# A change to a kernel

A Trainium2 kernel in raw Bass. Each change is traced through the code before it is run; then its result is given, and at the end why.

## The inputs

The reference program's inputs, by name, type and shape:

~~~text
L0_attn_x: float32 [4, 512, 512]
L0_attn_wq: float32 [512, 4096]
L0_attn_wk: float32 [512, 1024]
L0_attn_wv: float32 [512, 1024]
L0_attn_wo: float32 [4096, 512]
L0_ffn_weight: float32 [512, 512]
L0_ffn_scale_param: float32 [512]
L0_c: float32 [4, 512]
L0_wmod: float32 [512, 3072]
L1_attn_Wq: float32 [512, 512]
L1_attn_bq: float32 [512]
L1_attn_Wk: float32 [512, 512]
L1_attn_bk: float32 [512]
L1_attn_Wv: float32 [512, 512]
L1_attn_bv: float32 [512]
L1_attn_Wo: float32 [512, 512]
L1_attn_bo: float32 [512]
L1_ffn_route_w: float32 [8, 512]
L1_ffn_A: float32 [8, 16, 512]
L1_ffn_Bw: float32 [8, 512, 16]
L1_c: float32 [4, 512]
L1_wmod: float32 [512, 3072]
~~~

## The kernel

This version passes the check below. Parts that the changes do not touch are left out, as marked.

~~~python
from contextlib import ExitStack
import numpy as np
import concourse.bass as bass
from concourse import mybir
F32 = mybir.dt.float32
F32R = mybir.dt.float32r
BF16 = mybir.dt.bfloat16
I32 = mybir.dt.int32
ALU = mybir.AluOpType
ACT = mybir.ActivationFunctionType
AX = mybir.AxisListType
P = 128
B, T, D = 4, 512, 512
KT = D // P
HB = 2
NT = HB * T // P
TT = T // P
G, R0, HD = 8, 4, 128
H1, D1 = 32, 16
# ... lines 20 to 22 left out
MASKED = -1e30
MAGIC = 0x5F3759DF
LIMIT = 1000000.0
FIRST_SEM = 160
LANES = 32
def tables():
# ... lines 29 to 33 left out
    mid = (wave <= low) & (wave >= high)
# ... lines 35 to 39 left out
    mask = np.where(np.arange(P)[None, :] <= np.arange(P)[:, None], 0.0, MASKED)
# ... lines 41 to 44 left out
class Stage:
    def __init__(self, nc, name):
        self.nc, self.name, self.ctx, self.sems = nc, name, ExitStack(), []
    def __enter__(self):
        return self
    def sb(self, name, shape, dt=F32):
        return self.ctx.enter_context(self.nc.sbuf_tensor(f"{self.name}_{name}", shape, dt))
    def ps(self, name, shape):
        return self.ctx.enter_context(self.nc.psum_tensor(f"{self.name}_{name}", shape, F32))
    def sem(self, name):
        s = self.ctx.enter_context(self.nc.semaphore(f"{self.name}_{name}", num=FIRST_SEM + len(self.sems)))
        self.sems.append(s.num)
        return s
    def __exit__(self, *e):
        if e[0] is None:
            self.nc.all_engine_barrier(sems_to_clear=range(self.sems[0], self.sems[-1] + 1))
        return self.ctx.__exit__(*e)
class Held:
    pass
class SignWeights:
    def __init__(self, ctx, nc, a, sgn, half):
        self.a, self.sgn = a, sgn
        self.rs = ctx.enter_context(nc.sbuf_tensor(f"rs{half}", [P, D], F32))
    def sems(self, st):
        self.came = st.sem("came")
# ... lines 70 to 80 stand in the diff
        self.came = [st.sem(f"came{i}") for i in range(3)]
    def load(self, act):
        for i in range(3):
            act.dma_start(self.bias[:, i], self.a[("b1q", "b1k", "b1v")[i]]).then_inc(self.b_came, 16)
        for i in QKV_ORDER:
            act.dma_start(self.raw[:, i], self.a[("w1q", "w1k", "w1v")[i]].rearrange("(k p) n -> p k n", p=P)).then_inc(self.came[i], 16)
    def his(self, act):
        act.wait_ge(self.b_came, 48)
        for i in QKV_ORDER:
            act.wait_ge(self.came[i], 16)
            for k in range(KT):
                self.nc.scalar.copy(self.wh[:, i, k], self.raw[:, i, k]).then_inc(self.hi, 1)
    def lo_part(self, i, k):
        return self.nc.gpsimd.tensor_tensor(self.wl[:, i, k], self.raw[:, i, k], self.wh[:, i, k].bitcast(F32), ALU.subtract)
    def lo_of(self, pool, n):
        pool.wait_ge(self.hi, n + 1)
        self.lo_part(QKV_ORDER[n // KT], n % KT).then_inc(self.lo, 1)
class OutWeights:
    def __init__(self, ctx, nc, a, half):
        sb = lambda n, s, dt=F32: ctx.enter_context(nc.sbuf_tensor(f"{n}{half}", s, dt))
        self.a = a
        self.w = sb("out_w", [P, KT, D])
# ... lines 103 to 108 left out
class LoraWeights:
    def __init__(self, ctx, nc, a, half):
        sb = lambda n, s, dt=F32: ctx.enter_context(nc.sbuf_tensor(f"{n}{half}", s, dt))
        self.a = a
        self.NA = NE * R1 + NE
        self.wA, self.wB = sb("lora_wA", [P, KT, self.NA]), sb("lora_wB", [P, D])
# ... lines 115 to 122 left out
class OutGates:
    def __init__(self, ctx, nc, a, half):
        sb = lambda n, s, dt=F32: ctx.enter_context(nc.sbuf_tensor(f"{n}{half}", s, dt))
        self.a, self.half = a, half
        self.ga, self.gb = sb("out_ga", [P, HB, D]), sb("out_gb", [P, HB, D])
    def sems(self, st):
        self.came = st.sem("gates_came")
    def load(self, eng):
        for which, gate in ((2, self.ga), (3, self.gb)):
            for b in range(HB):
                eng.dma_start(gate[:, b, :], self.a["gates"][which, bass.ds(self.half * HB + b, 1), :].to_broadcast([P, D])
                              ).then_inc(self.came, 16)
    def landed(self, sp):
        sp.wait_ge(self.came, 16 * 2 * HB)
def load_gates(eng, held, a, which, half, sem):
# ... lines 138 to 143 stand in the diff
        QW = R0 * HD
        self.nc, self.a = nc, a
        self.raw_q, self.raw_kv, self.raw_o = shared[:, 0], sb("raw_kv", [P, 2, KT, HD]), shared[:, 1]
        self.qh, self.ql = sb("wqh", [P, KT, QW], F32R), sb("wql", [P, KT, QW], F32R)
        self.kvh, self.kvl = sb("wkvh", [P, 2, KT, HD], F32R), sb("wkvl", [P, 2, KT, HD], F32R)
        self.oh, self.ol = sb("woh", [P, R0, D], F32R), sb("wol", [P, R0, D], F32R)
    def load_qkv(self, eng, sem, g):
        QW = R0 * HD
        eng.dma_start(self.raw_q[:], self.a["wq"][:, bass.ds(g * QW, QW)].rearrange("(k p) n -> p k n", p=P)).then_inc(sem, 16)
        eng.dma_start(self.raw_kv[:], self.a["wkv"][:, :, bass.ds(g * HD, HD)].rearrange("w (k p) n -> p w k n", p=P)).then_inc(sem, 16)
    def load_o(self, eng, sem, g):
        QW = R0 * HD
        eng.dma_start(self.raw_o[:], self.a["wo"][bass.ds(g * QW, QW), :].rearrange("(h p) n -> p h n", p=P)).then_inc(sem, 16)
    def parts(self, what, i):
        if what == "q":
            s = slice(i * HD, (i + 1) * HD)
# ... lines 160 to 163 left out
    def split_hi(self, what, i):
        raw, hi, lo = self.parts(what, i)
        return self.nc.scalar.copy(hi, raw)
    def split_lo(self, what, i, engine=None):
        raw, hi, lo = self.parts(what, i)
        return (engine or self.nc.gpsimd).tensor_tensor(lo, raw, hi.bitcast(F32), ALU.subtract)
FIRST_PARTS = [("kv", 0), ("q", 0), ("kv", 1), ("q", 1), ("q", 2), ("q", 3)]
def stage_first(nc, held, a, half, weights):
    with Stage(nc, f"ln{half}") as st:
        x, y, hh, hl = held.x, held.y, held.hh, held.hl
        xn = st.sb("xn", [P, NT, D])
        hf = st.sb("hf", [P, HB * KT, T])
# ... lines 176 to 198 left out
        def load_x(eng, b):
            eng.dma_start(x[:, b * TT:(b + 1) * TT, :], a["x"][b * T:(b + 1) * T, :].rearrange("(j p) d -> p j d", p=P)).then_inc(x_in[b], 16)
        with nc.Block() as block:
            @block.sync
            def _(sp):
                if half == 0:
# ... lines 205 to 207 left out
                    for i in range(2):
                        sp.dma_start(wm[i][:], a["wmod0"][:, i * D:(i + 1) * D].rearrange("(k p) n -> p k n", p=P)).then_inc(wm_in[i], 16)
# ... lines 210 to 214 left out
            def _(pool):
                if half == 0:
                    nc.gpsimd.memset(held.silu[:], 0.0).then_inc(silu_clear, 1)
                if half:
                    pool.wait_ge(held.stored, 16 * NT)
# ... lines 220 to 224 left out
                for k in range(KT):
                    pool.wait_ge(act_hi, k + 1)
                    nc.gpsimd.tensor_tensor(hl[:, k, 0:T], hf[:, k, :], hh[:, k, 0:T].bitcast(F32), ALU.subtract).then_inc(pool_lo, 1)
                weight_los()
            @block.vector
            def _(dve):
# ... lines 231 to 271 left out
                else:
# ... lines 273 to 275 left out
                    for k in range(KT):
                        dve.wait_ge(scaled, k + 1)
                        nc.vector.tensor_copy(hh[:, k, 0:T], hf[:, k, :]).then_inc(act_hi, 1)
# ... lines 279 to 282 left out
                for k in range(KT):
                    if half:
                        dve.wait_ge(scaled, KT + k + 1)
                        nc.vector.tensor_copy(hh[:, k, T:2 * T], hf[:, KT + k, :]).then_inc(act_hi, 1)
# ... lines 287 to 320 left out
            def _(act):
# ... lines 322 to 336 left out
                if half == 0:
                    for i in range(2):
                        act.wait_ge(mod_full, i + 1)
                        nc.scalar.copy(kept[i][:], pM[i][:]).then_inc(mod_kept, 1)
                for b in range(HB):
# ... lines 342 to 344 left out
                    for k in range(KT):
                        i = b * KT + k
                        nc.scalar.activation(hf[:, i, :], pT[i][:], ACT.Identity,
                                             bias=held.modh[:, 0, 0, k, b:b + 1],
                                             scale=held.modh[:, 0, 1, k, b:b + 1]).then_inc(scaled, 1)
                    for k in range(KT if half == 0 else 0):
                        act.wait_ge(scaled, b * KT + k + 1)
                        nc.scalar.copy(hh[:, k, b * T:(b + 1) * T], hf[:, b * KT + k, :]).then_inc(act_hi, 1)
# ... lines 353 to 369 left out
NARROW = 192
# ... lines 371 to 375 left out
    at = [[] for _ in range(NH)]
# ... lines 377 to 390 left out
LATER = [(0, 2), (0, 5), (1, 2), (1, 5), (0, 3), (0, 4), (1, 0), (1, 1), (1, 3), (1, 4)]
# ... lines 392 to 394 left out
def stage_groups(nc, held, a, wts, half):
    QS = HD ** -0.5
    with Stage(nc, f"gqa{half}") as st:
# ... lines 398 to 436 left out
        later = LATER if half == 0 else []
# ... lines 438 to 470 left out
        with nc.Block() as block:
            @block.sync
            def _(sp):
# ... lines 474 to 486 left out
                for j, (l, c) in enumerate(later):
# ... lines 488 to 498 left out
                    if j == 6:
                        sp.wait_ge(gate_left, 1)
                        sp.dma_start(a["gates"].rearrange("g b (m p) -> (g b m) p", p=P), grow).then_inc(rows_out, 16)
# ... lines 502 to 512 left out
            def _(pe):
# ... lines 514 to 550 left out
                def scores(n):
                    u, r = n // R0, n % 2
                    q, k = PROJ.index(("Q", n)), PROJ.index(("K", u))
                    def part(i, parts):
                        s, c = S_AT[i]
                        t, wide = slice(i * P, (i + 1) * P), max((i + 1) * P, NARROW)
                        for m in parts:
                            qp, kp = ((qh, kh), (qh, kl), (ql, kh))[m]
# ... lines 559 to 570 left out
                    part(1, (2,)).then_inc(s_full, 1)
                    part(0, (2,))
                    part(2, (0, 1, 2)).then_inc(s_full, 1)
# ... lines 574 to 578 left out
                    part(3, (0, 1, 2)).then_inc(s_full, 1)
# ... lines 580 to 709 left out
                if later:
                    pe.wait_ge(chunk_left, len(later))
# ... lines 712 to 717 left out
            def _(act):
                def leave(e):
                    kind, i = PROJ[e]
                    act.wait_ge(proj_full, e + 1)
                    if kind == "V":
                        if i:
                            act.wait_ge(v_turned, i)
                        nc.scalar.copy(vt[:], bank[e][:]).then_inc(v_out, 1)
# ... lines 726 to 732 left out
                def value_his(u):
# ... lines 734 to 736 left out
                    nc.scalar.copy(vh[u % 2][:], pT[1][:]).then_inc(v_hi, 1)
                def exps(n):
                    r = n % 2
                    for s, tiles in enumerate(S_OF):
# ... lines 741 to 743 left out
                        for i in tiles:
                            p = prob[r][:, P_OFF[i]:P_OFF[i] + (i + 1) * P]
                            ins = nc.scalar.activation(p, p, ACT.Exp, scale=-1.0,
                                                       bias=nmax[r][:, i:i + 1], accum_out=den[r][:, i:i + 1])
                        ins.then_inc(exp_done, 1)
                def pt_his(n, ks):
                    for k in ks:
# ... lines 751 to 754 left out
                        nc.scalar.copy(pth[:, n % 2, c:c + w], pT[k % 2][:, 0:w]).then_inc(pt_hi, 1)
                def output_hi(p, part):
                    act.wait_ge(o_full, 2 * p + part + 1)
                    if p >= 2:
                        act.wait_ge(w_full, TT * (p - 1))
                    nc.scalar.copy(oh[p % 2][:, :, part * HALF_T:(part + 1) * HALF_T], (early, late)[part]).then_inc(o_hi, 1)
                def keep(j):
# ... lines 762 to 764 left out
                    nc.scalar.copy(kept[j % 2], pj[:]).then_inc(chunk_kept, 1)
# ... lines 766 to 821 left out
                if later:
                    act.wait_ge(chunk_left, 6)
                    act.wait_ge(chunk_full, len(later))
# ... lines 825 to 829 left out
            def _(dve):
# ... lines 831 to 872 left out
                def output_lo(p, part):
                    dve.wait_ge(o_hi, 2 * p + part + 1)
# ... lines 875 to 937 left out
                def sign_scale():
# ... lines 939 to 941 left out
                    nc.vector.tensor_scalar(row_scale[:], row_scale[:], 1.0 / D, 1e-8, ALU.mult, ALU.max).then_inc(scale_step, 1)
# ... lines 943 to 1010 left out
            def _(pool):
# ... lines 1012 to 1021 left out
                def rope_lo_part(e):
# ... lines 1023 to 1027 left out
                    hi, lo = (kh[i % 2], kl[i % 2]) if kind == "K" else (qh[i % 2], ql[i % 2])
                    nc.gpsimd.tensor_tensor(lo[:], full[r % 2][:], hi[:].bitcast(F32), ALU.subtract).then_inc(rope_lo, 1)
# ... lines 1030 to 1044 left out
                AHEAD = 0 if later else TT - 1
                for n in range(NH):
# ... lines 1047 to 1050 left out
                        rope_lo_part(e)
                    for what, i, group, user in SPLITS[n]:
                        done += 1
# ... lines 1054 to 1061 stand in the diff
        stats, mv = st.sb("stats", [P, 2, NT, 6]), st.sb("mv", [P, 2, NT, 2])
        var, half_var, rstd, step, shift = (st.sb(n, [P, 2, NT]) for n in ("var", "half_var", "rstd", "step", "shift"))
        clip = [st.sb(f"clip{i}", [P, D]) for i in range(2)]
        nan = [st.sb(f"nan{i}", [P, D], I32) for i in range(2)]
        zeros = held.mask[:, 0:P].rearrange("p (o x) -> p o x", o=1).to_broadcast([P, D // P, P])
        wild = [st.sb(f"wild{i}", [P, D], I32) for i in range(2)]
        pT = [st.ps(f"pT{k}", [P, T]) for k in range(KT)]
        pF = [st.ps(f"pF{i}", [P, D]) for i in range(4)]
# ... lines 1070 to 1077 left out
        signs.sems(st)
        qkv.sems(st)
        for loaded in later:
            loaded.sems(st)
        NEWTON = 3
        wh, wl, bias = qkv.wh, qkv.wl, qkv.bias
        flat = [sgn[:, i, :] for i in range(KT)]
        rest = [hf[1][:, i, :] for i in range(KT)]
# ... lines 1086 to 1098 stand in the diff
        def batch(i):
            return i % HB
        def item_bank(n):
            return pT[n % KT] if n < NI or n // KT == NI // KT + 1 else pF[n % KT]
        with nc.Block() as block:
            @block.sync
            def _(sp):
                signs.load(sp)
                qkv.load(sp)
                for loaded in later:
                    loaded.load(sp)
                sp.wait_ge(own_gated, 1)
                sp.wait_ge(gated, TT - 1)
# ... lines 1112 to 1118 stand in the diff
                        for d in range(4):
                            sp.dma_start(a["vp"][b, :, :, 4 * m + d].rearrange("r g x -> g r x"),
                                         src[32 * d:32 * d + 32].rearrange("p (r x) -> p r x", r=4)).then_inc(stored[n % NB], 16)
                    else:
                        sp.wait_ge(flipped, kq[n] + 1)
                        dst = a["kp" if w == 1 else "qp"][b, :, 4 * m:4 * m + 4].rearrange("j d l x -> (d l) j x")
# ... lines 1125 to 1132 stand in the diff
                    b = batch(i)
                    t = slice(b * T, (b + 1) * T)
                    for k in ks:
                        pool.wait_ge(h_hi, k + 1)
                        nc.gpsimd.tensor_tensor(hl[:, k, t], hf[0][:, k], hh[:, k, t].bitcast(F32), ALU.subtract).then_inc(h_lo, 1)
# ... lines 1138 to 1146 left out
                for n in range(KT):
                    qkv.lo_of(pool, n)
# ... lines 1149 to 1153 left out
                qkv.lo_of(pool, KT)
                qkv.lo_of(pool, KT + 1)
                apply_gate(TT + 3)
# ... lines 1157 to 1163 stand in the diff
                    nc.gpsimd.tensor_tensor(bg[b][:], bo, gates.ga[:, b], ALU.mult).then_inc(bias_gated, 1)
                for j in range(NT):
# ... lines 1166 to 1168 left out
            def _(dve):
# ... lines 1170 to 1205 left out
                def examine(j):
                    dve.wait_ge(full, j + 1)
                    if j == 0:
                        dve.wait_ge(signs.came, 16)
# ... lines 1210 to 1217 left out
                    nc.vector.copy_predicated(y[:, j].rearrange("p (o x) -> p o x", x=P), nan[j % 2][:].rearrange("p (o x) -> p o x", x=P), zeros).then_inc(put, 1)
# ... lines 1219 to 1235 left out
                def flip(n):
                    if n >= NB:
                        dve.wait_ge(stored[n % NB], stored_by[n - NB])
                    dve.wait_ge(left, n + 1)
                    nc.vector.transpose(rest[n % NB], flat[kq[n] % KT]).then_inc(flipped, 1)
                dve.wait_ge(qkv.b_came, 48)
                nc.vector.tensor_scalar(bias[:, 0], bias[:, 0], D1 ** -0.5, None, ALU.mult).then_inc(b_scaled, 1)
# ... lines 1243 to 1245 left out
                for k in range(KT):
                    dve.wait_ge(scaled, (LAST - 1) * KT + k + 1)
                    nc.vector.tensor_copy(hh[:, k, T:2 * T], hf[0][:, k]).then_inc(last_hi, 1)
                    dve.wait_ge(last_hi, k + 1)
                    nc.vector.tensor_tensor(hl[:, k, T:2 * T], hf[0][:, k], hh[:, k, T:2 * T].bitcast(F32), ALU.subtract).then_inc(last_lo, 1)
# ... lines 1251 to 1254 left out
            def _(pe):
# ... lines 1256 to 1280 left out
                def project(n):
# ... lines 1282 to 1289 left out
                    for k in range(KT):
                        if n % NI == 0:
                            pe.wait_ge((h_lo, last_lo)[b], k + 1)
                        if b == 0 and m == 0:
                            pe.wait_ge(qkv.lo, QKV_ORDER.index(w) * KT + k + 1)
# ... lines 1295 to 1308 left out
            def _(act):
                def features(i):
# ... lines 1311 to 1321 left out
                    for k in range(KT):
# ... lines 1323 to 1325 left out
                        nc.scalar.activation(hf[b if i < HB else 0][:, k], (pF if i == LAST else pT)[k][:], ACT.Identity, **by).then_inc(scaled, 1)
                        if i == HB:
                            nc.scalar.activation(hh[:, k, t], pT[k][:], ACT.Identity, **by).then_inc(h_hi, 1)
                def leave(n):
                    w, b, m = items[n]
                    act.wait_ge(p_full, n + 1)
                    if w == 2:
                        if n >= NB:
                            act.wait_ge(stored[n % NB], stored_by[n - NB])
                        nc.scalar.activation(rest[n % NB].rearrange("p (r l j) -> p j r l", r=4, j=4),
                                             item_bank(n)[:].rearrange("p (j r l) -> p j r l", j=4, r=4), ACT.Identity,
                                             bias=bias[:, w, m:m + 1]).then_inc(left, 1)
# ... lines 1338 to 1342 left out
                    nc.scalar.activation(flat[kq[n] % KT], item_bank(n)[:], ACT.Identity, bias=bias[:, w, m:m + 1],
                                         scale=D1 ** -0.5 if w == 0 else 1.0).then_inc(left, 1)
                features(1)
                qkv.his(act)
                features(2)
                act.wait_ge(full, NT)
                for n in range(TURN):
                    leave(n)
# ... lines 1351 to 1374 stand in the diff
        top = [st.sb(f"top{i}", [P, TC, 1]) for i in range(NR)]
        rden = [st.sb(f"rden{i}", [P, LC, 4, 1]) for i in range(2)]
        o = [st.sb(f"o{b}", [P, D1, 4, LO]) for b in range(HB)]
# ... lines 1378 to 1384 stand in the diff
        best_v, best = st.sb("best_v", [P, TT, 1]), st.sb("best", [P, TT, 1])
        rank, route = st.sb("rank", [P, TT, NE]), st.sb("route", [P, TT, NE])
        zg = [st.sb(f"zg{i}", [P, D]) for i in range(2)]
        pS = [st.ps(f"pS{i}", [P, TC, H1]) for i in range(NS)]
        pOf = [st.ps(f"pO{i}", [P, D]) for i in range(NO)]
# ... lines 1390 to 1400 stand in the diff
        at_in = [[st.sem(f"at_in{b}{j}") for j in range(TT)] for b in range(HB)]
        p_full, p_gated, x_new, stat_done, newton, xn_done = (st.sem(n) for n in (
# ... lines 1403 to 1411 left out
        HALF = CHUNKS // HB
# ... lines 1413 to 1422 left out
        def wait_bank(pe, kind, j):
# ... lines 1424 to 1436 left out
                pe.wait_ge(a_left, i + 1)
            if was == "w":
# ... lines 1439 to 1461 stand in the diff
                eng.dma_start(at[32 * q:32 * q + 32, :, b * T + j * P:b * T + (j + 1) * P], src).then_inc(at_in[b][j], 16)
# ... lines 1463 to 1474 stand in the diff
                if half + 1 < B // HB:
                    sp.wait_ge(s_full, CU * (UNITS1 - NK // 2))
# ... lines 1477 to 1486 left out
                for j in range(NT):
                    sp.wait_ge(added, j + 1)
                    sp.dma_start(a["out"][half * HB * T + j * P:half * HB * T + (j + 1) * P, :], x[:, j, :]).then_inc(held.stored, 16)
                if half + 1 < B // HB:
                    sp.wait_ge(next_in, 16 * HB)
                else:
                    sp.wait_ge(held.stored, 16 * NT * (half + 1))
            @block.tensor
# ... lines 1495 to 1513 stand in the diff
                        pe.wait_ge(o_left, c - NO + 1)
                    for l in range(LC):
                        for j in range(4):
                            mm = pe.matmul(pO[c % NO][32 * j:32 * j + 32, l], pt[c % NR][:, 4 * l + j, :],
                                           bd[u % NV][:, :, :, s0 + 4 * l + j], start=True, stop=True)
# ... lines 1519 to 1532 left out
                def down(j):
                    pe.wait_ge(scaled, KT * (j + 1))
                    wait_bank(pe, "a", j)
                    for k in range(KT):
                        mm = pe.matmul(bank("a", j)[:, 0:NA], hf[:, j % TT, k], ws.wA[:, k, :],
# ... lines 1538 to 1545 left out
                def up(j):
                    pe.wait_ge(w_left, group_of(j) + 1)
                    wait_bank(pe, "u", j)
                    pe.matmul(bank("u", j)[:], wtT[:, j % TT * P:(j % TT + 1) * P], ws.wB[:], start=True, stop=True).then_inc(z_full, 1)
# ... lines 1550 to 1584 left out
            def _(act):
# ... lines 1586 to 1588 left out
                def feature(j):
# ... lines 1590 to 1593 left out
                    for k in range(KT):
                        nc.scalar.activation(hf[:, j % TT, k], bank("t", j)[:, k * P:(k + 1) * P], ACT.Identity,
                                             bias=held.modh[:, 1, 2, k, b:b + 1], scale=held.modh[:, 1, 3, k, b:b + 1]).then_inc(scaled, 1)
                def lowered(j):
# ... lines 1598 to 1600 left out
                    nc.scalar.copy(hs[:, j % TT, :], bank("a", j)[:, 0:NA]).then_inc(a_left, 1)
                def weights_left(g):
                    act.wait_ge(w_turned, g + 1)
                    if g:
# ... lines 1605 to 1613 stand in the diff
                        if c >= NR:
                            act.wait_ge(masked, c - NR + 1)
# ... lines 1616 to 1621 stand in the diff
                feature(0)
                feature(1)
# ... lines 1624 to 1641 left out
            def _(dve):
# ... lines 1643 to 1667 left out
                def output(c):
                    b, l0 = c // HALF, c % HALF * LC
                    dve.wait_ge(pv_full, c + 1)
                    nc.vector.reciprocal(rden[c % 2][:], pO[c % NO][:, :, :, D1:]).then_inc(recip, 1)
                    dve.wait_ge(recip, c + 1)
                    nc.vector.tensor_tensor(o[b][:, :, :, l0:l0 + LC].rearrange("p x j l -> p l j x"), pO[c % NO][:, :, :, 0:D1],
                                            rden[c % 2][:].to_broadcast([P, LC, 4, D1]), ALU.mult).then_inc(o_left, 1)
# ... lines 1675 to 1702 left out
                def choose(g):
                    tiles = [j % TT for j in groups[g]]
                    s = slice(tiles[0], tiles[-1] + 1)
                    wide = [P, len(tiles), NE]
# ... lines 1707 to 1718 left out
                    for j in tiles:
                        ins = nc.vector.tensor_tensor(wt[:, j, :].rearrange("p (e r) -> p e r", e=NE),
                                                      hs[:, j, 0:NE * R1].rearrange("p (e r) -> p e r", e=NE),
                                                      route[:, j, :].rearrange("p (e o) -> p e o", o=1).to_broadcast([P, NE, R1]), ALU.mult)
# ... lines 1723 to 1738 left out
                def next_scales():
# ... lines 1740 to 1745 left out
                    for _ in range(NEWTON):
                        link(nc.vector.tensor_tensor(t, r, r, ALU.mult))
# ... lines 1748 to 1757 stand in the diff
                    if c < CHUNKS:
                        tops(c)
# ... lines 1760 to 1781 left out
                gated(7)
                if nexts:
# ... lines 1784 to 1795 stand in the diff
                        pool.wait_ge(turned, c - NR + 1)
                    nc.gpsimd.tensor_tensor(prob[c % NR][:], sc[c % NR][:], top[c % NR][:].to_broadcast([P, TC, H1]),
# ... lines 1798 to 1801 left out
def build(nc, a):
    with ExitStack() as ctx:
        sb = lambda n, s, dt=F32: ctx.enter_context(nc.sbuf_tensor(n, s, dt))
        held = Held()
        W = 3 * T + P + NE + B
        held.consts = sb("consts", [P, W])
        held.cosT, held.sinT = held.consts[:, 0:T], held.consts[:, T:2 * T]
        held.ident = held.consts[:, 2 * T:2 * T + P]
        held.mask = held.consts[:, 2 * T + P:3 * T + P]
        held.ranks = held.consts[:, 3 * T + P:3 * T + P + NE]
        held.pick = held.consts[:, 3 * T + P + NE:]
        held.modT = sb("modT", [P, 2, 4, KT, B])
        held.silu = sb("silu", [P, KT, 2, LANES])
        held.mean_var, held.rstd, held.shift = sb("mean_var", [P, TT, 2]), sb("rstd", [P, TT]), sb("shift", [P, TT])
        held.x, held.y = sb("x", [P, NT, D]), sb("y", [P, NT, D])
        held.gate = sb("gate", [P, HB, D])
# ... lines 1818 to 1829 stand in the diff
                    wts = GroupWeights(gctx, nc, a, half, held.shared)
                    stage_first(nc, held, a, half, wts)
                    stage_groups(nc, held, a, wts, half)
            with ExitStack() as octx:
# ... lines 1834 to 1847 stand in the diff
    import concourse.bacc as _bacc
    from concourse import mybir as _mybir
# ... lines 1850 to 1852 left out
    dim_head = _np.arange(D).reshape(H1, D1).T.reshape(-1)
    arrays = {
        "x": i["L0_attn_x"].reshape(B * T, D), "wq": wq, "wkv": _np.stack([i["L0_attn_wk"], i["L0_attn_wv"]]),
# ... lines 1856 to 1862 left out
        "routeT": i["L1_ffn_route_w"].T, "loraAT": i["L1_ffn_A"].reshape(NE * R1, D).T,
        "loraBT": i["L1_ffn_Bw"].transpose(0, 2, 1).reshape(NE * R1, D), "tables": tables(),
# ... lines 1865 to 1868 left out
    a["out"] = nc.dram_tensor("out", (B * T, D), F32, kind="ExternalOutput").ap()
    a["gates"] = nc.dram_tensor("gates", (4, B, D), F32).ap()
    a["row_scale"] = nc.dram_tensor("row_scale", (D,), F32).ap()
    for n, shape in (("qp", (HB, 4, D1, LO, P)), ("kp", (HB, 4, D1, LO, P)), ("vp", (HB, 4, H1, D1, P))):
# ... lines 1873 to 1876 left out
~~~

## The check

Each version is built for the chip and then run in the instruction-level simulator with its race detector on. The run must end, and the outputs must be finite and agree with the reference within bounds. A version can fail by a data race, a semaphore race, a deadlock, NaN or inf, wrong values, a read of memory that it has not written, or a refusal by the build. The simulator fills memory that was never written with NaN and refuses most reads of bytes that still belong to an earlier tile.

## Change 1, to the kernel above

~~~diff
--- before.py
+++ after.py
@@ -70,11 +70,12 @@
     def load(self, sp):
         sp.dma_start(self.rs[:], self.a["row_scale"].rearrange("(o d) -> o d", o=1).to_broadcast([P, D])).then_inc(self.came, 16)
 QKV_ORDER = (2, 1, 0)
+STORES = HB * (64 + 16 + 16)
 class QkvWeights:
-    def __init__(self, ctx, nc, a, half):
+    def __init__(self, ctx, nc, a, raw, half):
         sb = lambda n, s, dt=F32: ctx.enter_context(nc.sbuf_tensor(f"{n}{half}", s, dt))
         self.nc, self.a = nc, a
-        self.raw, self.bias = sb("qkv_raw", [P, 3, KT, D]), sb("qkv_bias", [P, 3, KT])
+        self.raw, self.bias = raw, sb("qkv_bias", [P, 3, KT])
         self.wh, self.wl = sb("qkv_wh", [P, 3, KT, D], F32R), sb("qkv_wl", [P, 3, KT, D], F32R)
     def sems(self, st):
         self.b_came, self.hi, self.lo = st.sem("b_came"), st.sem("ahead_hi"), st.sem("ahead_lo")
@@ -138,6 +139,31 @@
     for b in range(HB):
         eng.dma_start(held.gate[:, b, :], a["gates"][which, half * HB + b:half * HB + b + 1, :].to_broadcast([P, D])).then_inc(sem, 16)
     eng.wait_ge(sem, 16 * HB)
+VW = D1 + 1
+UB = 4
+LO = 32
+LU = LO // UB
+ROWS = 4 * D1
+AHEAD_UNITS = 2
+class HeadTiles:
+    def __init__(self, held, raw):
+        flat = raw[:].rearrange("p i k n -> p (i k n)")
+        wide = 4 * VW * 4 * LU
+        self.kd0 = held.y[:].rearrange("p (j h) (s g) -> p j (h s) g", j=4, g=H1)
+        self.bd = [flat[:, i * wide:(i + 1) * wide].rearrange("p (r x s) -> p r x s", r=4, x=VW) for i in range(AHEAD_UNITS)]
+        self.qq0 = flat[:, AHEAD_UNITS * wide:AHEAD_UNITS * wide + LU * P].rearrange("p (l x) -> p l x", l=LU)
+def unit_rows(u):
+    return slice(ROWS * (u % 2), ROWS * (u % 2) + ROWS)
+def load_unit_query(eng, a, u, qq, sem):
+    ls = slice(u % UB * LU, u % UB * LU + LU)
+    eng.dma_start(qq[unit_rows(u)], a["qp"][u // UB, :, :, ls, :].rearrange("j d l x -> (j d) l x")).then_inc(sem, 16)
+def load_unit_key(eng, a, u, kd, j, sem):
+    ls, p0 = slice(u % UB * LU, u % UB * LU + LU), ROWS * (u % 2) + D1 * j
+    eng.dma_start(kd[p0:p0 + D1, j], a["kp"][u // UB, j, :, ls, :].rearrange("d l (r h) -> d (l r) h", h=H1)).then_inc(sem, 16)
+def load_unit_values(eng, a, u, bd, sem):
+    l0 = u % UB * LU
+    for r in range(4):
+        eng.dma_start(bd[32 * r:32 * r + 32, r, 0:D1], a["vp"][u // UB, r, :, :, 4 * l0:4 * l0 + 4 * LU]).then_inc(sem, 16)
 class GroupWeights:
     def __init__(self, ctx, nc, a, half, shared):
         sb = lambda n, s, dt=F32: ctx.enter_context(nc.sbuf_tensor(f"{n}{half}", s, dt))
@@ -1054,8 +1080,7 @@
                         pool.wait_ge(w_hi, done)
                         wts.split_lo(what, i).then_inc(w_lo, 1)
                 first_gates(range(AHEAD, TT))
-LO = 32
-def stage_middle(nc, held, a, hf, signs, qkv, gates, later, kd0, half):
+def stage_middle(nc, held, a, hf, signs, qkv, gates, later, heads, half):
     with Stage(nc, f"mid{half}") as st:
         x, y, hh, hl, gate = held.x, held.y, held.hh, held.hl, held.gate
         sgn, rs = signs.sgn, signs.rs
@@ -1086,13 +1111,14 @@
         NB = len(rest)
         bo, bg = wild[0][:].bitcast(F32), clip
         b_scaled, p_full, left, flipped = (st.sem(n) for n in ("b_scaled", "p_full", "left", "flipped"))
-        stored = [st.sem(f"stored{i}") for i in range(NB)]
+        stored = held.rows_stored
+        v_zeroed, ones, unit_in = st.sem("v_zeroed"), st.sem("ones"), st.sem("unit_in")
         k_zeroed, bo_in, bias_gated, biased = (st.sem(n) for n in ("k_zeroed", "bo_in", "bias_gated", "biased"))
         items = [(w, b, m) for b in range(HB) for w in QKV_ORDER for m in range(KT)]
         N, NI = len(items), len(items) // HB
         TURN = 7
         kq = [sum(w != 2 for w, _, _ in items[:n]) for n in range(N)]
-        total, stored_by = [0] * NB, []
+        total, stored_by = [half * STORES] * NB, []
         for n, (w, b, m) in enumerate(items):
             total[n % NB] += 64 if w == 2 else 16
             stored_by.append(total[n % NB])
@@ -1112,7 +1138,23 @@
                 load_gates(sp, held, a, 1, half, gate_in)
                 sp.wait_ge(put, NT)
                 sp.dma_start(bo, a["b1o"].rearrange("(o d) -> o d", o=1).to_broadcast([P, D])).then_inc(bo_in, 16)
+                def load_ahead(part):
+                    u = part // 2
+                    if part == 0:
+                        for i in range(NI - NB, NI):
+                            sp.wait_ge(stored[i % NB], stored_by[i])
+                        sp.wait_ge(qkv.lo, 3 * KT)
+                        sp.wait_ge(k_zeroed, 1)
+                    if part % 2 == 0:
+                        load_unit_query(sp, a, u, heads.qq0, unit_in)
+                        for j in range(4):
+                            load_unit_key(sp, a, u, heads.kd0, j, unit_in)
+                    else:
+                        sp.wait_ge(ones, 4 * (u + 1))
+                        load_unit_values(sp, a, u, heads.bd[u], unit_in)
                 for n, (w, b, m) in enumerate(items):
+                    if n >= NI + KT + 1 and n - NI - KT - 1 < 2 * AHEAD_UNITS:
+                        load_ahead(n - NI - KT - 1)
                     src = rest[n % NB]
                     if w == 2:
                         sp.wait_ge(left, n + 1)
@@ -1125,8 +1167,7 @@
                         sp.dma_start(dst, src.rearrange("p (j x) -> p j x", j=4)).then_inc(stored[n % NB], 16)
                 for loaded in later:
                     loaded.landed(sp)
-                for i in range(NB):
-                    sp.wait_ge(stored[i], total[i])
+                sp.wait_ge(unit_in, 16 * 9 * AHEAD_UNITS)
             @block.gpsimd
             def _(pool):
                 def low(i, ks):
@@ -1157,7 +1198,14 @@
                 for n in range(KT + 2, 3 * KT):
                     qkv.lo_of(pool, n)
                 pool.wait_ge(turned, 2 * HB - 1)
-                nc.gpsimd.memset(kd0[:], 0.0).then_inc(k_zeroed, 1)
+                nc.gpsimd.memset(heads.kd0[:], 0.0).then_inc(k_zeroed, 1)
+                for u in range(AHEAD_UNITS):
+                    pool.wait_ge(qkv.lo, 3 * KT)
+                    nc.gpsimd.memset(heads.bd[u], 0.0).then_inc(v_zeroed, 1)
+                    pool.wait_ge(v_zeroed, u + 1)
+                    for r in range(4):
+                        nc.gpsimd.memset(heads.bd[u][32 * r:32 * r + 32, r, D1], 1.0).then_inc(ones, 1)
+                        pool.wait_ge(ones, 4 * u + r + 1)
                 pool.wait_ge(bo_in, 16)
                 gates.landed(pool)
                 for b in range(HB):
@@ -1351,24 +1399,20 @@
                 features(3)
                 for n in range(TURN, N):
                     leave(n)
-VW = D1 + 1
-UB = 4
-LU = LO // UB
 LC = 4
 TC = 4 * LC
 CU = LU // LC
 UNITS1 = UB * HB
-ROWS = 4 * D1
 CHUNKS = UNITS1 * CU
 LAG = 4
 BEHIND = 6
-def stage_heads_and_finish(nc, held, a, kd0, out, ws, gates, half):
+def stage_heads_and_finish(nc, held, a, heads, late_hf, out, ws, gates, half):
     with Stage(nc, f"tail{half}") as st:
         NR, NS, NO, NK, NV = 4, 2, 3, 4, 3
         x, ga, gb, NA = held.x, gates.ga, gates.gb, ws.NA
-        kd = [kd0, st.sb("kd1", [P, 4, 4 * LU, H1])]
-        qq = [st.sb(f"qq{i}", [P, LU, P]) for i in range(NK // 2)]
-        bd = [st.sb(f"bd{i}", [P, 4, VW, 4 * LU]) for i in range(NV)]
+        kd = [heads.kd0, st.sb("kd1", [P, 4, 4 * LU, H1])]
+        qq = [heads.qq0, st.sb("qq1", [P, LU, P])]
+        bd = heads.bd + [st.sb(f"bd{i}", [P, 4, VW, 4 * LU]) for i in range(AHEAD_UNITS, NV)]
         sc = [st.sb(f"sc{i}", [P, TC, H1]) for i in range(NR)]
         prob = [st.sb(f"prob{i}", [P, TC, H1]) for i in range(NR)]
         pt = [st.sb(f"pt{i}", [P, TC, H1]) for i in range(NR)]
@@ -1378,7 +1422,7 @@
         at = held.shared[:].rearrange("p a k t -> p (a k t)").rearrange("p (k t) -> p k t", k=KT)
         yg = [st.sb(f"yg{i}", [P, D]) for i in range(2)]
         xn = st.sb("xn", [P, TT, D])
-        hf = st.sb("hf", [P, TT, KT, P])
+        hf = late_hf[:].rearrange("p j (k t) -> p j k t", k=KT)
         stats, mv = st.sb("stats", [P, NT, 6]), st.sb("mv", [P, NT, 2])
         var, half_var, rstd, step = (st.sb(n, [P, NT]) for n in ("var", "half_var", "rstd", "step"))
         hs, wt, wtT = st.sb("hs", [P, TT, NA]), st.sb("wt", [P, TT, NE * R1]), st.sb("wtT", [P, T])
@@ -1390,11 +1434,11 @@
         pO = [p[:, 0:LC * 4 * VW].rearrange("p (l r x) -> p l r x", l=LC, r=4) for p in pOf]
         pG = [st.ps(f"pG{i}", [P, D]) for i in range(8 - NS - NO)]
         banks = [p[:] for p in pG] + [p[:].rearrange("p t h -> p (t h)") for p in pS] + [p[:] for p in pOf]
-        qk_in = [st.sem(f"qk_in{u}") for u in range(UNITS1)]
-        v_in = [st.sem(f"v_in{u}") for u in range(UNITS1)]
+        qk_in = {u: st.sem(f"qk_in{u}") for u in range(AHEAD_UNITS, UNITS1)}
+        v_in = {u: st.sem(f"v_in{u}") for u in range(AHEAD_UNITS, UNITS1)}
         next_in = st.sem("next_in")
         k_zeroed = st.sem("k_zeroed")
-        v_zeroed, ones = [st.sem(f"v_zeroed{i}") for i in range(NV)], [st.sem(f"ones{i}") for i in range(NV)]
+        v_zeroed, ones = st.sem("v_zeroed"), st.sem("ones")
         s_full, copied, top_done, shifted, exp_done, masked, turned = (st.sem(n) for n in (
             "s_full", "copied", "top_done", "shifted", "exp_done", "masked", "turned"))
         pv_full, recip, o_left = st.sem("pv_full"), st.sem("recip"), st.sem("o_left")
@@ -1439,23 +1483,17 @@
                 pe.wait_ge(w_left, i + 1)
             if was == "u":
                 pe.wait_ge(z_gated, i + 1)
-        def rows(u):
-            return slice(ROWS * (u % 2), ROWS * (u % 2) + ROWS)
         def load_scores(eng, u):
-            b, ls, i = u // UB, slice(u % UB * LU, u % UB * LU + LU), u % NK // 2
-            eng.dma_start(qq[i][rows(u)], a["qp"][b, :, :, ls, :].rearrange("j d l x -> (j d) l x")).then_inc(qk_in[u], 16)
-            if u == 2:
-                eng.wait_ge(k_zeroed, 1)
+            i = u % NK // 2
+            load_unit_query(eng, a, u, qq[i], qk_in[u])
             for j in range(4):
-                p0 = ROWS * (u % 2) + D1 * j
-                eng.dma_start(kd[i][p0:p0 + D1, j], a["kp"][b, j, :, ls, :].rearrange("d l (r h) -> d (l r) h", h=H1)
-                              ).then_inc(qk_in[u], 16)
+                if u == AHEAD_UNITS:
+                    eng.wait_ge(k_zeroed, j + 1)
+                load_unit_key(eng, a, u, kd[i], j, qk_in[u])
         def load_values(eng, u):
-            b, l0 = u // UB, u % UB * LU
             if u < NV:
-                eng.wait_ge(ones[u], 4)
-            for r in range(4):
-                eng.dma_start(bd[u % NV][32 * r:32 * r + 32, r, 0:D1], a["vp"][b, r, :, :, 4 * l0:4 * l0 + 4 * LU]).then_inc(v_in[u], 16)
+                eng.wait_ge(ones, 4)
+            load_unit_values(eng, a, u, bd[u % NV], v_in[u])
         def gather(eng, b, j):
             for q in range(4):
                 src = o[b][32 * j:32 * j + 32].rearrange("p (k q) r l -> p q k (r l)", q=4)[:, q]
@@ -1463,12 +1501,15 @@
         with nc.Block() as block:
             @block.sync
             def _(sp):
-                for u in range(UNITS1 + 1):
-                    if u < UNITS1 and u != 1:
+                for u in range(AHEAD_UNITS, UNITS1 + 1):
+                    if u == UB:
+                        for stored in held.rows_stored:
+                            sp.wait_ge(stored, STORES * (half + 1))
+                    if u < UNITS1:
                         if u >= NK:
                             sp.wait_ge(s_full, CU * (u - NK + 1))
                         load_scores(sp, u)
-                    if u:
+                    if u > AHEAD_UNITS:
                         if u > NV:
                             sp.wait_ge(pv_full, CU * (u - NV))
                         load_values(sp, u - 1)
@@ -1495,19 +1536,19 @@
             def _(pe):
                 def scores(c):
                     u, l0 = c // CU, c % CU * LC
-                    if c % CU == 0:
+                    if c % CU == 0 and u >= AHEAD_UNITS:
                         pe.wait_ge(qk_in[u], 80)
                     if c >= NS:
                         pe.wait_ge(copied, c - NS + 1)
                     for l in range(LC):
                         for r in range(4):
                             mm = pe.matmul(pS[c % NS][32 * r:32 * r + 32, 4 * l:4 * l + 4, :],
-                                           qq[u % NK // 2][rows(u), l0 + l, r * H1:(r + 1) * H1],
-                                           kd[u % NK // 2][rows(u), :, 4 * (l0 + l) + r, :], start=True, stop=True)
+                                           qq[u % NK // 2][unit_rows(u), l0 + l, r * H1:(r + 1) * H1],
+                                           kd[u % NK // 2][unit_rows(u), :, 4 * (l0 + l) + r, :], start=True, stop=True)
                     mm.then_inc(s_full, 1)
                 def weigh(c):
                     u, s0 = c // CU, c % CU * TC
-                    if c % CU == 0:
+                    if c % CU == 0 and u >= AHEAD_UNITS:
                         pe.wait_ge(v_in[u], 64)
                     pe.wait_ge(turned, c + 1)
                     if c >= NO:
@@ -1605,9 +1646,7 @@
                         act.wait_ge(z_full, TT)
                     c = slice(groups[g][0] % TT * P, (groups[g][-1] % TT + 1) * P)
                     nc.scalar.copy(wtT[:, c], bank("w", g)[:, c]).then_inc(w_left, 1)
-                load_scores(act, 1)
-                zeros = held.mask[:, 0:P].rearrange("p (o x) -> p o x", o=1).to_broadcast([P, 4 * LU, P])
-                nc.scalar.copy(kd[1][:].rearrange("p j (s r) g -> p (j s) (r g)", r=4), zeros).then_inc(k_zeroed, 1)
+                zeros = held.mask[:, 0:P].rearrange("p (o x) -> p o x", o=1).to_broadcast([P, LU, P])
                 for c in range(CHUNKS + 1):
                     if c < CHUNKS:
                         act.wait_ge(s_full, c + 1)
@@ -1616,6 +1655,9 @@
                         nc.scalar.copy(sc[c % NR][:], pS[c % NS][:]).then_inc(copied, 1)
                     if c:
                         exps(c - 1)
+                    if c < 2:
+                        for j in (2 * c, 2 * c + 1):
+                            nc.scalar.copy(kd[1][:, j].rearrange("p (s r) g -> p s (r g)", r=4), zeros).then_inc(k_zeroed, 1)
                 act.wait_ge(o_left, CHUNKS)
                 for j in (1, 3):
                     gather(act, 1, j)
@@ -1748,10 +1790,6 @@
                         link(nc.vector.tensor_tensor(t, t, h, ALU.mult))
                         link(nc.vector.scalar_tensor_tensor(r, t, 1.5, r, ALU.add, ALU.mult))
                     nc.vector.scalar_tensor_tensor(held.next_shift[:], held.next_mv[:, :, 0], -1.0, r, ALU.mult, ALU.mult)
-                nc.vector.memset(bd[0][:], 0.0).then_inc(v_zeroed[0], 1)
-                dve.wait_ge(v_zeroed[0], 1)
-                for r in range(4):
-                    nc.vector.memset(bd[0][32 * r:32 * r + 32, r, D1], 1.0).then_inc(ones[0], 1)
                 for c in range(CHUNKS + BEHIND):
                     if c >= BEHIND:
                         output(c - BEHIND)
@@ -1784,12 +1822,11 @@
                     next_scales()
             @block.gpsimd
             def _(pool):
-                for i in range(1, NV):
-                    nc.gpsimd.memset(bd[i][:], 0.0).then_inc(v_zeroed[i], 1)
-                    pool.wait_ge(v_zeroed[i], 1)
-                    for r in range(4):
-                        nc.gpsimd.memset(bd[i][32 * r:32 * r + 32, r, D1], 1.0).then_inc(ones[i], 1)
-                        pool.wait_ge(ones[i], r + 1)
+                nc.gpsimd.memset(bd[AHEAD_UNITS][:], 0.0).then_inc(v_zeroed, 1)
+                pool.wait_ge(v_zeroed, 1)
+                for r in range(4):
+                    nc.gpsimd.memset(bd[AHEAD_UNITS][32 * r:32 * r + 32, r, D1], 1.0).then_inc(ones, 1)
+                    pool.wait_ge(ones, r + 1)
                 for c in range(CHUNKS):
                     pool.wait_ge(top_done, c + 1)
                     if c >= NR:
@@ -1818,12 +1855,12 @@
         held.shared = sb("shared", [P, 2, KT, T])
         held.next_mv, held.next_rstd, held.next_shift = sb("next_mv", [P, NT, 2]), sb("next_rstd", [P, NT]), sb("next_shift", [P, NT])
         held.stored = ctx.enter_context(nc.semaphore("stored", num=FIRST_SEM - 1))
+        held.rows_stored = [ctx.enter_context(nc.semaphore(f"rows_stored{i}", num=FIRST_SEM - 2 - i)) for i in range(KT)]
         def features(fctx, name):
             fsb = lambda n, s, dt=F32: fctx.enter_context(nc.sbuf_tensor(f"{name}_{n}", s, dt))
             held.hh, held.hl = fsb("hh", [P, KT, HB * T], F32R), fsb("hl", [P, KT, HB * T], F32R)
         for half in range(B // HB):
             held.modh = held.modT[:, :, :, :, half * HB:(half + 1) * HB]
-            kd0 = held.y[:].rearrange("p (j h) (s g) -> p j (h s) g", j=4, g=H1)
             with ExitStack() as fctx:
                 features(fctx, f"first{half}")
                 with ExitStack() as gctx:
@@ -1834,14 +1871,17 @@
                 out = OutWeights(octx, nc, a, half)
                 lora = LoraWeights(octx, nc, a, half)
                 gates = OutGates(octx, nc, a, half)
+                raw = octx.enter_context(nc.sbuf_tensor(f"qkv_raw{half}", [P, 3, KT, D], F32))
+                late_hf = octx.enter_context(nc.sbuf_tensor(f"late_hf{half}", [P, KT, T], F32))
+                heads = HeadTiles(held, raw)
                 with ExitStack() as qctx:
                     features(qctx, f"second{half}")
-                    qkv = QkvWeights(qctx, nc, a, half)
+                    qkv = QkvWeights(qctx, nc, a, raw, half)
                     with ExitStack() as sctx:
-                        hf = [held.shared[:, 0], sctx.enter_context(nc.sbuf_tensor(f"mid{half}_hf1", [P, KT, T], F32))]
+                        hf = [held.shared[:, 0], late_hf]
                         signs = SignWeights(sctx, nc, a, held.shared[:, 1], half)
-                        stage_middle(nc, held, a, hf, signs, qkv, gates, (gates, out, lora), kd0, half)
-                stage_heads_and_finish(nc, held, a, kd0, out, lora, gates, half)
+                        stage_middle(nc, held, a, hf, signs, qkv, gates, (gates, out, lora), heads, half)
+                stage_heads_and_finish(nc, held, a, heads, late_hf, out, lora, gates, half)
             held.x, held.y = held.y, held.x
 def kernel(**inputs):
     import numpy as _np
~~~

### Trace

1. Hunks in order.
 - STORES is added, and QkvWeights takes `raw` from outside.
 - HeadTiles and the unit loaders are new. They view held.y as kd0 and `raw` as bd[0], bd[1] and qq0.
 - stage_middle takes `heads`. `stored` becomes held.rows_stored, with totals based at half*STORES. v_zeroed, ones and unit_in are new.
 - SP gains load_ahead, and its final drain of `stored` becomes a wait on unit_in.
 - Pool in the middle stage also clears bd[0] and bd[1].
 - Tail: bd, qq and hf come from outside, and the qk_in and v_in dicts start at unit 2. k_zeroed counts four planes, and rows_stored is waited at u == UB. PE skips its waits for units 0 and 1. Act clears kd[1] in its loop, and the DVE clear is gone.
 - build: semaphores 158 down to 155, with raw and late_hf in octx.

2. Aliasing sizes. `wide = 4 * VW * 4 * LU` = 4*17*4*8 = 2176 elements. Two of them end at 4352, and qq0 takes 8*128 = 1024 up to 5376. raw has 3*4*512 = 6144, so the views are in bounds and disjoint. late_hf [P,4,512] viewed as [P,4,4,128] matches the old hf shape.

3. Space. In the middle stage the same buffers exist, only allocated in a different scope. The tail gains 24576 + 8192 and loses 4096 + 2*8704 + 8192, a net of +3072 bytes. NE = 8 and R1 = 16 are assumed, because their lines are left out.
 - Held: 6704 + 512 + 1024 + 64 + 32768 + 4096 + 16384 + 128 = 61680.
 - octx: 8192 + 2176 + 2048 + 8192 + 24576 + 8192 = 53376.
 - Tail, large tiles: kd1 16384, qq1 4096, bd2 8704, sc/prob/pt 24576, top and rden 384, o 16384, yg 4096, xn 8192.
 - Tail, the rest: stats group 384, hs/wt/wtT 6272, best/rank/route 288, zg 4096, next_stats and next_var/next_half/next_step 288. The tail sums to 94144.
 - The total is 209200. The Trainium skill's SBUF page gives about 208 KiB usable, so about 3,600 bytes remain. The middle stage, by the same method, adds features 32768, wh/wl/bias 49200, rs 2048 and stage tiles 13120 to 115056, giving 212192. That is larger than the tail and unchanged, so the tail is not the peak.

4. Semaphore totals. 24 items run over four slots. Per batch a slot gets 64 + 16 + 16 = 96, so 192 for two batches, equal to STORES = 2*96. The numbers 155 to 158 lie below the stage range that starts at 160, so `sems_to_clear` never clears them. Half 1 starts at 192, matching `[half * STORES] * NB`. Whether the builder reserves those numbers is not printed; 159 was already used this way.

5. Can load_ahead read batch 0 rows too early? Part 0 comes at n = 17 and waits stored_by[8..11]. Items 12 to 16 were already issued on the same semaphores. Could their increments satisfy the wait early? Item 12 has w == 2, and leave(12) waits stored_by[8] before it writes rest[0]; SP issues its store only after `left`. Item 16 has w == 1, and flip(16) waits stored_by[12]. Stores within a slot are therefore serial, and the value stored_by[8] can only mean that items 0, 4 and 8 landed. This covers qp, kp and vp of b = 0, hence units 0 to 3.

6. Is raw dead when it is overwritten? Its readers are the act copies (`hi`) and lo_part (`lo`). lo_of waits hi at n+1, so lo >= 12 means both sets have finished. Pool issues 0..3, then 4, 5, then 6..11, which is 12. SP waits `qkv.lo, 3 * KT` before qq0, and Pool waits it before each bd memset. The skill's GPSIMD page says Pool order is no barrier between cores; here the semaphore orders them, and v_zeroed orders the ones after the zeros.

7. Values. Unit 0 waits ones >= 4 and unit 1 waits ones >= 8. Pool's last increments are 4*1+4 = 8, so both are met. The DMA writes 0:D1 and the memset writes column D1, which are disjoint. kd0 is cleared at the same place as before, after turned >= 3, and the key loads wait k_zeroed. The query load and the four key loads of unit 0 use rows 0 to 63, unit 1 rows 64 to 127.

8. Deadlock in the middle stage? SP at n = 17 has already stored item 16, so act has passed features(3), and turned >= 3 is needed no later than that. Pool needs nothing from SP's loop for its clears: bo_in was issued before the loop, and its wait follows them. Blocked items 17 onward feed none of Pool's clears. This closes.

9. Stage end. unit_in counts 1 + 4 + 4 = 9 DMAs per unit, and 16*9*2 = 288 is their full total. The barrier follows, so PE may skip its waits for u < 2. The last row stores may still be reading rest, which is late_hf, and writing DRAM. late_hf lives in octx, so no new tensor takes its bytes.

10. Who first overwrites late_hf? feature(0) on act does, after the chunk loop. SP waits all four rows_stored at 192*(half+1) when u == 4, then issues load_scores(4). PE waits qk_in[4], s_full follows, and act waits s_full for those chunks before feature(0). This chain orders the write. It also orders all b = 1 DRAM reads after their stores. Units 2 and 3 are batch 0 and were covered in step 5 by the same SP queue's wait.

11. Tail loop on SP.
 - u=2: load_scores(2) into slot 1.
 - u=3: load_scores(3), then load_values(2) after ones >= 4.
 - u=4: s_full >= 2, load_scores(4), pv_full >= 2, load_values(3) into bd[0].
 - u=8: load_values(7) after pv_full >= 10.

 The dict keys 2 to 7 are all created and waited. The load removed from act was unit 1, which is now preloaded.

12. kd[1] clearing. Act at c = 0 clears planes 0 and 1, at c = 1 planes 2 and 3. Load j waits k_zeroed >= j+1 and writes only plane j. ScalarE is strict FIFO, so the count identifies the planes. Could act stall before plane 3? It needs s_full 2 and the exps(0) inputs, which come from chunks 0 and 1 with preloaded operands and from Pool after bd[2] is ready. None waits on SP's unit 2. Unit 3 follows all four waits. The shape `[P, 8, 128]` matches the new `zeros`.

13. Removed waits: the vector memset of bd[0] and its `ones[0]` are replaced by Pool in the middle stage. The old drain of `stored` is replaced by step 10. In the next half held.y is swapped, and HeadTiles is rebuilt after the swap. The load of the next x into y still waits s_full >= 12, past kd0's last units 4 and 5. The new operands are SBUF fp32 on Pool, act and DMA, none in PSUM for Pool.

14. Weighing. No fault follows from the printed lines. The riskiest access is the row stores crossing the stage barrier while late_hf becomes the tail's hf. It is closed by `sp.wait_ge(stored, STORES * (half + 1))` ahead of unit 4. Remaining doubt lies in the semaphore numbers 155 to 158 and in left-out users of renamed items. The forecast is a pass.

Verdict before the run: it passes the check (chance of passing: 85 in 100).

### Result

The version passed the check. It also gave the right result on a Trainium2 chip.

## Why change 1 passed

A near version failed with a data race:

~~~text
RaceCondition: Serialization hazard (Pool instruction with Q7 core 0 writing SBUF partitions 32-47 then Pool instruction with Q7 core 2 writing SBUF partitions 32-47): the earlier instruction is Pool instruction #367 and engine Pool is only synchronized with Pool instructions through #365 when the current instruction issues; two Q7 cores both reading, or both writing, the same 16 SBUF partitions at the same time can corrupt data and hang the Pool engine (seen on trn2 hardware). Make the Pool engine wait for the earlier instruction's completion before it issues the current one.
Earlier instruction:
[cut]
~~~

From that version to this one:

~~~diff
--- before.py
+++ after.py
@@ -1206,4 +1206,5 @@
                     for r in range(4):
                         nc.gpsimd.memset(heads.bd[u][32 * r:32 * r + 32, r, D1], 1.0).then_inc(ones, 1)
+                        pool.wait_ge(ones, 4 * u + r + 1)
                 pool.wait_ge(bo_in, 16)
                 gates.landed(pool)
@@ -1826,4 +1827,5 @@
                 for r in range(4):
                     nc.gpsimd.memset(bd[AHEAD_UNITS][32 * r:32 * r + 32, r, D1], 1.0).then_inc(ones, 1)
+                    pool.wait_ge(ones, r + 1)
                 for c in range(CHUNKS):
                     pool.wait_ge(top_done, c + 1)
~~~

The easiest place to break is the run of one-writes that now sits among full-height Pool instructions. A Pool compute instruction counts its Q7 cores from its operand's start partition (a settled fact). So `heads.bd[u][32 * r:32 * r + 32, r, D1]` at r = 1 has core 0 writing partitions 32-47. The full `nc.gpsimd.memset(heads.bd[u], 0.0)` has core 2 writing them. Different bytes give no protection, because the message's rule is about two cores on the same 16 partitions. The Trainium skill's "GPSIMD Engine Reference" says consecutive Pool instructions are no barrier between cores.

In one direction `pool.wait_ge(v_zeroed, u + 1)` orders the zeros before the ones. In the other, `pool.wait_ge(ones, 4 * u + r + 1)` completes every one-write before the next bank's memset or the later bias multiply.

The near version lacks that line and its tail twin `pool.wait_ge(ones, r + 1)`. Its message names core 0, then core 2, on 32-47. The pair is likely the r = 1 write (#367), two after the awaited zero memset (#365), and the full memset of `heads.bd[1]`. The message is cut, so this is inferred. The tail has the same shape before its `prob` tensor_tensor. Its `top_done` wait is not shown to cover the ones; that case alone was not run.

The trace in hindsight. The forecast was right. Steps 5, 6 and 10 close the row-store and aliasing risks, and the space sums recount to 209200 and 212192. The trace missed the hazard that the near version shows. Step 6 orders "the ones after the zeros" by v_zeroed, and step 7 counts ones up to 8 for the SP loads. Neither asks what holds the next full Pool instruction behind the r = 1 write, nor quotes the in-loop wait on ones. Steps 3 and 14 lean on left-out lines. The result settles the doubts about semaphore numbers 155 to 158 and about left-out users of renamed items.

To carry over. When a change puts Pool writes starting at partition 32, 64 or 96 beside full-height Pool instructions, count the Q7 cores from each operand's start partition. Then find a completion wait or an explicit drain on the Pool queue in both directions, even where the bytes differ.
